# Pool-engine ordering of the start-up fills of kA, kB and v_sb in the fused transformer-layer kernel

A Trainium2 kernel in raw Bass, reviewed for correctness before it was run.

## The reference

~~~python
import numpy as np
import jax
import jax.numpy as jnp
def _softmax(x, axis=-1):
    return jax.nn.softmax(x, axis=axis)
def _gelu(x):
    return jax.nn.gelu(x, approximate=True)
def _silu(x):
    return jax.nn.silu(x)
def _sigmoid(x):
    return jax.nn.sigmoid(x)
def _layernorm(x, axis=-1, eps=1e-05):
    m = jnp.mean(x, axis=axis, keepdims=True)
    v = jnp.var(x, axis=axis, keepdims=True)
    return (x - m) / jnp.sqrt(v + eps)
def _scatter_add(tgt, idx, src, axis=0):
    return tgt.at[idx].add(src)
def _segment_sum(src, seg, n):
    return jax.ops.segment_sum(src, seg, n)
kernel_name = 'mk_lm_tower_d1_tok_ids768_r4_87e100'
def setup_inputs(seed: int=0):
    np.random.seed(seed)
    _w = jnp.asarray
    def _rec_inputs():
        import jax
        import jax.numpy as jnp
        _rk = jax.random.key(seed)
        x = jax.random.randint(jax.random.fold_in(_rk, 1), (8, 1024), 0, 31999, jnp.int32)
        mask_BS_i2_0 = jnp.where(jnp.ones((8, 1024), dtype=bool), 2, 0).astype(jnp.int32)
        return (x, mask_BS_i2_0)
    x, mask_BS_i2_0 = _rec_inputs()
    def _L0_tok_setup():
        import jax, jax.numpy as jnp
        import numpy as np
        VOCAB = 8000
        DIM = 192
        BATCH = 8
        SEQ = 512
        def _sinusoidal_pos(seq_len, dim):
            pos = jnp.arange(seq_len, dtype=jnp.float32)[:, None]
            ids = jnp.arange(dim, dtype=jnp.float32)[None, :]
            even_exp = jnp.floor(ids / 2.0) * 2.0 / dim
            angle = pos / jnp.power(10000.0, even_exp)
            return jnp.where(jnp.arange(dim) % 2 == 0, jnp.sin(angle), jnp.cos(angle))
        key = jax.random.key(seed)
        k1, k2, k3, k4 = jax.random.split(key, 4)
        input_tensor = jax.random.randint(k1, (BATCH, SEQ), 0, VOCAB)
        segment_label = jax.random.randint(k2, (BATCH, SEQ), 0, 3)
        token_table = jax.random.normal(k3, (VOCAB, DIM), dtype=jnp.float32) * 0.02
        segm_table = jax.random.normal(k4, (3, DIM), dtype=jnp.float32) * 0.02
        token_table = token_table.at[0].set(0.0)
        segm_table = segm_table.at[0].set(0.0)
        return {'input_tensor': input_tensor, 'segment_label': segment_label, 'token_table': token_table, 'segm_table': segm_table}
    _L0_tok_all = _L0_tok_setup()
    _L0_tok_in = {k: v for k, v in _L0_tok_all.items() if k in ('token_table', 'segm_table')}
    del _L0_tok_all
    def _L0_attn_setup():
        import jax, jax.numpy as jnp
        import numpy as np
        B, N, C = (8, 256, 192)
        H = 12
        D = C // H
        SCALE = D ** (-0.5)
        EPS = 1e-05
        def _layer_norm(x):
            mean = x.mean(-1, keepdims=True)
            var = ((x - mean) ** 2).mean(-1, keepdims=True)
            return (x - mean) / jnp.sqrt(var + EPS)
        key = jax.random.key(seed)
        k1, k2, k3 = jax.random.split(key, 3)
        x = jax.random.normal(k1, (B, N, C), dtype=jnp.float32)
        qkv_weight = jax.random.normal(k2, (3 * C, C), dtype=jnp.float32) * C ** (-0.5)
        proj_weight = jax.random.normal(k3, (C, C), dtype=jnp.float32) * C ** (-0.5)
        return {'x': x, 'qkv_weight': qkv_weight, 'proj_weight': proj_weight}
    _L0_attn_all = _L0_attn_setup()
    _L0_attn_in = {k: v for k, v in _L0_attn_all.items() if k in ('qkv_weight', 'proj_weight')}
    del _L0_attn_all
    def _L0_ffn_setup():
        import jax, jax.numpy as jnp
        import numpy as np
        QN, QP = (-8, 7)
        def round_pass(x):
            return x + jax.lax.stop_gradient(jnp.round(x) - x)
        def _quant_act(x, alpha_a):
            a = alpha_a.mean()
            return round_pass(jnp.clip(x / a, QN, QP))
        def _quant_w(w, alpha_w):
            return round_pass(jnp.clip(w / alpha_w[:, None], QN, QP))
        key = jax.random.key(seed)
        ks = jax.random.split(key, 9)
        B, S, D, H = (16, 256, 192, 768)
        def unif(k, shape):
            return jax.random.uniform(k, shape, jnp.float32, 0.02, 0.1)
        return {'x0': jax.random.normal(ks[0], (B, S, D), jnp.float32), 'w1': jax.random.normal(ks[1], (H, D), jnp.float32) * 0.02, 'b1': jax.random.normal(ks[2], (H,), jnp.float32) * 0.02, 'alpha_w1': unif(ks[3], (H,)), 'alpha_a1': unif(ks[4], (D,)), 'w2': jax.random.normal(ks[5], (D, H), jnp.float32) * 0.02, 'b2': jax.random.normal(ks[6], (D,), jnp.float32) * 0.02, 'alpha_w2': unif(ks[7], (D,)), 'alpha_a2': unif(ks[8], (H,))}
    _L0_ffn_all = _L0_ffn_setup()
    _L0_ffn_in = {k: v for k, v in _L0_ffn_all.items() if k in ('w1', 'b1', 'alpha_w1', 'alpha_a1', 'w2', 'b2', 'alpha_w2', 'alpha_a2')}
    del _L0_ffn_all
    return {'x': x, 'mask_BS_i2_0': mask_BS_i2_0, 'L0_tok_token_table': _L0_tok_in['token_table'], 'L0_tok_segm_table': _L0_tok_in['segm_table'], 'L0_attn_qkv_weight': _L0_attn_in['qkv_weight'], 'L0_attn_proj_weight': _L0_attn_in['proj_weight'], 'L0_ffn_w1': _L0_ffn_in['w1'], 'L0_ffn_b1': _L0_ffn_in['b1'], 'L0_ffn_alpha_w1': _L0_ffn_in['alpha_w1'], 'L0_ffn_alpha_a1': _L0_ffn_in['alpha_a1'], 'L0_ffn_w2': _L0_ffn_in['w2'], 'L0_ffn_b2': _L0_ffn_in['b2'], 'L0_ffn_alpha_w2': _L0_ffn_in['alpha_w2'], 'L0_ffn_alpha_a2': _L0_ffn_in['alpha_a2']}
def reference(x, mask_BS_i2_0, L0_tok_token_table, L0_tok_segm_table, L0_attn_qkv_weight, L0_attn_proj_weight, L0_ffn_w1, L0_ffn_b1, L0_ffn_alpha_w1, L0_ffn_alpha_a1, L0_ffn_w2, L0_ffn_b2, L0_ffn_alpha_w2, L0_ffn_alpha_a2):
    import jax
    import jax.numpy as jnp
    def _L0_tok_ref(input_tensor, segment_label, token_table, segm_table):
        import jax, jax.numpy as jnp
        import numpy as np
        VOCAB = 8000
        DIM = 192
        BATCH = 8
        SEQ = 512
        def _sinusoidal_pos(seq_len, dim):
            pos = jnp.arange(seq_len, dtype=jnp.float32)[:, None]
            ids = jnp.arange(dim, dtype=jnp.float32)[None, :]
            even_exp = jnp.floor(ids / 2.0) * 2.0 / dim
            angle = pos / jnp.power(10000.0, even_exp)
            return jnp.where(jnp.arange(dim) % 2 == 0, jnp.sin(angle), jnp.cos(angle))
        batch, seq = input_tensor.shape
        pos = _sinusoidal_pos(seq, token_table.shape[1])
        tokens_embed = token_table[input_tensor]
        segments_embed = segm_table[segment_label]
        return segments_embed + pos[None, :, :] + tokens_embed
    def _L0_attn_ref(x, qkv_weight, proj_weight):
        import jax, jax.numpy as jnp
        import numpy as np
        B, N, C = (8, 256, 192)
        H = 12
        D = C // H
        SCALE = D ** (-0.5)
        EPS = 1e-05
        def _layer_norm(x):
            mean = x.mean(-1, keepdims=True)
            var = ((x - mean) ** 2).mean(-1, keepdims=True)
            return (x - mean) / jnp.sqrt(var + EPS)
        Bx, Nx, Cx = x.shape
        qkv = x @ qkv_weight.T
        qkv = qkv.reshape(Bx, Nx, 3, H, D).transpose(2, 0, 3, 1, 4)
        q, k, v = (qkv[0], qkv[1], qkv[2])
        q = _layer_norm(q) * SCALE
        k = _layer_norm(k)
        attn = jnp.einsum('bhnd,bhmd->bhnm', q, k)
        attn = jax.nn.softmax(attn, axis=-1)
        out = jnp.einsum('bhnm,bhmd->bhnd', attn, v)
        out = out.transpose(0, 2, 1, 3).reshape(Bx, Nx, Cx)
        return out @ proj_weight.T
    def _L0_ffn_ref(x0, w1, b1, alpha_w1, alpha_a1, w2, b2, alpha_w2, alpha_a2):
        import jax, jax.numpy as jnp
        import numpy as np
        QN, QP = (-8, 7)
        def round_pass(x):
            return x + jax.lax.stop_gradient(jnp.round(x) - x)
        def _quant_act(x, alpha_a):
            a = alpha_a.mean()
            return round_pass(jnp.clip(x / a, QN, QP))
        def _quant_w(w, alpha_w):
            return round_pass(jnp.clip(w / alpha_w[:, None], QN, QP))
        xq = _quant_act(x0, alpha_a1)
        wq1 = _quant_w(w1, alpha_w1)
        x1 = jnp.einsum('bsd,hd->bsh', xq, wq1)
        x1 = x1 * alpha_w1 * alpha_a1.mean() + b1
        x1 = jax.nn.gelu(x1, approximate=False)
        x1 = jnp.clip(x1, -10.0, 10.0)
        hq = _quant_act(x1, alpha_a2)
        wq2 = _quant_w(w2, alpha_w2)
        x2 = jnp.einsum('bsh,dh->bsd', hq, wq2)
        x2 = x2 * alpha_w2 * alpha_a2.mean() + b2
        return x2
    h = _L0_tok_ref(x, mask_BS_i2_0, L0_tok_token_table, L0_tok_segm_table)
    h = h + _L0_attn_ref(_layernorm(h, axis=-1), L0_attn_qkv_weight, L0_attn_proj_weight)
    h = h + _L0_ffn_ref(_layernorm(h, axis=-1), L0_ffn_w1, L0_ffn_b1, L0_ffn_alpha_w1, L0_ffn_alpha_a1, L0_ffn_w2, L0_ffn_b2, L0_ffn_alpha_w2, L0_ffn_alpha_a2)
    return h
_drawn_inputs = setup_inputs
def setup_inputs(seed=0):
    import zlib
    import numpy as np
    out = dict(_drawn_inputs(seed))
    spreads = {}
    factors = {'L0_ffn_b1': 5.012,
     'L0_ffn_alpha_a2': 64.0,
     'L0_ffn_alpha_w1': 2.802,
     'L0_ffn_alpha_w2': 3.183}
    for name, (base, spread) in spreads.items():
        noise = np.random.default_rng([zlib.crc32(name.encode()), seed]).standard_normal(out[name].shape)
        drawn = base * np.exp(spread * noise) if base else spread * noise
        out[name] = jnp.asarray(drawn.astype(out[name].dtype))
    for name, factor in factors.items():
        out[name] = (out[name] * factor).astype(out[name].dtype)
    return out
~~~

## The kernel before

This version failed with a data race:

~~~text
RaceCondition: Serialization hazard (Pool instruction with Q7 core 4 writing SBUF partitions 64-79 then Pool instruction with Q7 core 0 writing SBUF partitions 64-79): the earlier instruction is Pool instruction #11 and engine Pool is only synchronized with Pool instructions through #7 when the current instruction issues; two Q7 cores both reading, or both writing, the same 16 SBUF partitions at the same time can corrupt data and hang the Pool engine (seen on trn2 hardware). Make the Pool engine wait for the earlier instruction's completion before it issues the current one.
Earlier instruction:
I-166 :  PL TensorScalarAffineSelect out=[dt.bfloat16@ident_b_set:[[128, 128], [1, 128]]] in=[R[Pool_val_1065353216_167], dt.bfloat16@ident_b_set:[[128, 128], [1, 128]]] base=0 pattern=[[-1, 128]] channel_multiplier=1 compare_op=AluOpType.not_equal fill_value=nan  update:S[ident_ready]++1
Current instruction:
I-220 :  PL Memset out=[dt.float32@kA_set+393216:[[6144, 64], [1, 3072]]] mode=Const constant=0  update:S[filled]++1
~~~

~~~python
from contextlib import ExitStack
import concourse.bass as bass
from concourse import mybir
F32 = mybir.dt.float32
F16 = mybir.dt.float16
BF16 = mybir.dt.bfloat16
I32 = mybir.dt.int32
ALU = mybir.AluOpType
ACT = mybir.ActivationFunctionType
X = mybir.AxisListType.X
P = 128
B, SEQ = 8, 1024
C = 192
H, D = 12, 16
HID = 768
TB = SEQ // P
TH = TB // 2
NQ = TH * P
HALVES = 2 * B
KC = C // 2
HB = HID // P
WB = 3 * C // KC
GH = 4
HG = H // GH
VE = D + 1
VW = H * VE + 2 * D - VE
GROUPS = 2 * H
UNITS = HG * TB
EPS = 1e-5
QN, QP = -8.0, 7.0
GELU_CLIP = 10.0
ROUND = 1.5 * 2.0 ** 23
MAGIC = float(0x5F3759DF)
QK_SCALE = 64.0
SCORE_SCALE = D ** -0.5 / QK_SCALE ** 2
ORDER = ("Y0 Y1 P0 Y2 Y3 A0 F0 A1 F1 A2 F2 A3 F3 B0 C0 B1 C1 r0 B2 C2 r1 B3 r2 C3 r3 R0 G0 G1 n0 G2 G3 n1 "
         "H0 H1 D0 H2 H3 L0 E0 D1 E1 n2 D2 E2 I0 I1 n3 D3 I2 I3 E3 X0 X1 X2 X3 X4 X5")
WORK = [(w[0], int(w[1])) for w in ORDER.split()]
JOBS = [w for w in WORK if w[0] in "ABCDEFGHIXY"]
BANKS = 3
X_UNIT = 21
LAG = {**dict.fromkeys("ABCDE", 2), **dict.fromkeys("FGHIX", -1), "Y": -2}
PER_HALF = {**dict.fromkeys("ABCDEFGHIY", TH), "X": HB}
EVACS = {"B": 2, "E": 2}
def job_half(kind, s):
    return s + LAG[kind]
def job_runs(kind, s0):
    return 0 <= job_half(kind, s0) < HALVES
def unit_work():
    units = [[] for _ in range(UNITS)]
    n = 0
    for kind, t in WORK:
        if kind == "X":
            units[X_UNIT].append((kind, t))
            continue
        units[max(n - 1, 0) // 2 if kind in "rRnLP" else n // 2].append((kind, t))
        n += kind not in "rRnLP"
    assert n <= 2 * X_UNIT
    return units
UNIT_WORK = unit_work()
def slots(u):
    work = UNIT_WORK[u]
    if u == X_UNIT:
        return work[:BANKS], work[BANKS:]
    first = [i for i, w in enumerate(work) if w in JOBS]
    cut = first[1] if len(first) > 1 else len(work)
    return work[:cut], work[cut:]
def bank_of(job):
    return JOBS.index(job) % BANKS
def job_before(job, s0):
    at = JOBS.index(job)
    for back in (0, 1):
        for other in reversed(JOBS[:at] if back == 0 else JOBS):
            if bank_of(other) == bank_of(job) and job_runs(other[0], s0 - back):
                return other, back
    return None
def layer(nc, x_tok, x_seg, tok_table, seg_table, w_qkv, w_proj, w1, b1, aw1, aa1, w2, b2, aw2, aa2,
          pos, out):
    ctx = ExitStack()
    with ctx:
        def sb(name, shape, dt=F32):
            return ctx.enter_context(nc.sbuf_tensor(name, shape, dt))
        def sem(name):
            return ctx.enter_context(nc.semaphore(name))
        h_all = sb("h_all", [P, B * TB * C])
        probs = sb("probs", [P, 2, GH, NQ])
        qT = sb("qT", [P, 2, H // 2, SEQ], F16)
        kA = sb("kA", [P, 2, H // 2, SEQ], F16)
        kB = sb("kB", [P, 2, H // 2, SEQ], F16)
        v_sb = sb("v_sb", [P, 2, TB, VW])
        hn = sb("hn", [P, TH, C])
        hT = sb("hT", [KC, TH, 2, P])
        stack = sb("stack", [P, 2, 2, H, 4, D], F16)
        o_sb = sb("o_sb", [P, HG, NQ])
        xq = sb("xq", [P, TH, C], BF16)
        xqT = sb("xqT", [KC, 2, NQ], BF16)
        gelu = sb("gelu", [P, HB, NQ])
        hq = sb("hq", [P, HB, NQ], BF16)
        o_nat, oT = hn, hT
        gelu_f = gelu[:].rearrange("p j n -> p (j n)")
        xf = gelu_f[:, 0:TH * C].rearrange("p (t c) -> p t c", c=C)
        qkn = gelu_f[:, 0:2 * C]
        y_sb = gelu_f[:, TH * C:2 * TH * C].rearrange("p (t c) -> p t c", c=C)
        sq = gelu_f[:, 2 * TH * C:4 * TH * C].rearrange("p (t c) -> p t c", c=2 * C)
        qk = hq[:].rearrange("p j n -> p (j n)").bitcast(F32).rearrange("p (t c) -> p t c", c=2 * C)
        st = sb("st", [P, TH, 6])
        mv = sb("mv", [P, TH, 2])
        va, ra, wa = sb("va", [P, TH]), sb("ra", [P, TH]), sb("wa", [P, TH])
        vq, rq, wq_ = (sb(n, [P, TH, GROUPS]) for n in ("vq", "rq", "wq_"))
        rsum = sb("rsum", [P, H])
        gate_sb = sb("gate_sb", [P, 1])
        wT = sb("wT", [KC, 2, 3 * C])
        wmean = sb("wmean", [KC, 2, GROUPS])
        wpT = sb("wpT", [KC, 2, C])
        w1T = sb("w1T", [KC, 2, HID], BF16)
        w2T = sb("w2T", [P, HB, C], BF16)
        a1, ia1, a2, ia2 = (sb(n, [P, 1]) for n in ("a1", "ia1", "a2", "ia2"))
        bound, qlo, qhi = (sb(n, [P, 1]) for n in ("bound", "qlo", "qhi"))
        aw1_sb, iaw1, s1_sb, b1_sb = (sb(n, [P, HB]) for n in ("aw1_sb", "iaw1", "s1_sb", "b1_sb"))
        aw2c, iaw2 = sb("aw2c", [KC, 2]), sb("iaw2", [KC, 2])
        s2_row, b2_row = sb("s2_row", [P, C]), sb("b2_row", [P, C])
        ident = sb("ident", [P, P])
        ident_h = sb("ident_h", [P, P], F16)
        ident_b = sb("ident_b", [P, P], BF16)
        idx_in = sb("idx_in", [P, 2, B, TB], I32)
        idx_f = sb("idx_f", [P, 2, B, TB])
        idx = sb("idx", [P, 2, B * TB], I32)
        start_f = probs[:].rearrange("p a g n -> p (a g n)")
        hq_f = hq[:].rearrange("p j n -> p (j n)")
        wq_nat = start_f[0:KC, 0:WB * C].rearrange("p (r c) -> p r c", c=C)
        wp_nat = start_f[0:KC, WB * C:(WB + 2) * C].rearrange("p (r c) -> p r c", c=C)
        aa1_in = start_f[:, (WB + 2) * C:(WB + 3) * C]
        aa2_in = start_f[:, (WB + 3) * C:(WB + 3) * C + HID]
        w1_nat = gelu_f[:, 0:HB * C].rearrange("p (j c) -> p j c", c=C)
        w2_nat = gelu_f[0:KC, HB * C:HB * C + 2 * HID].rearrange("p (r h) -> p r h", h=HID)
        w1_q = hq_f[:, 0:HB * C].rearrange("p (j c) -> p j c", c=C)
        w2_q = hq_f[0:KC, HB * C:HB * C + 2 * HID].rearrange("p (r h) -> p r h", h=HID)
        ps_s = ctx.enter_context(nc.psum_tensor("ps_s", [P, GH, NQ], F32))
        ps_o = ctx.enter_context(nc.psum_tensor("ps_o", [P, NQ], F32))
        ps_j = ctx.enter_context(nc.psum_tensor("ps_j", [P, BANKS, 512], F32))
        idx_loaded, w_loaded, aw_loaded = sem("idx_loaded"), sem("w_loaded"), sem("aw_loaded")
        pos_loaded, seg_added, tok_added = sem("pos_loaded"), sem("seg_added"), sem("tok_added")
        idx_ready, ident_ready, filled = sem("idx_ready"), sem("ident_ready"), sem("filled")
        pool_step, dve_step = sem("pool_step"), sem("dve_step")
        weights_q, weights_mm, weights_ready = sem("weights_q"), sem("weights_mm"), sem("weights_ready")
        hn_ready, stack_ready, xq_ready, hq_ready = (
            sem(n) for n in ("hn_ready", "stack_ready", "xq_ready", "hq_ready"))
        scores_mm, exp_done, heads_mm, heads_out = (
            sem(n) for n in ("scores_mm", "exp_done", "heads_mm", "heads_out"))
        out_ready, stored = sem("out_ready"), sem("stored")
        job_mm = {k: sem(f"{k}_mm") for k in PER_HALF}
        job_out = {k: sem(f"{k}_out") for k in PER_HALF}
        def nth(half, t, per):
            return half * per + (t + 1)
        def out_count(job, half):
            kind, t = job
            return (half * PER_HALF[kind] + (t + 1)) * EVACS.get(kind, 1)
        def h_tile(half, t):
            return h_all[:, bass.ds(half * (TH * C) + t * C, C)]
        def bank(job):
            return ps_j[:, bank_of(job), :]
        def bank16(job, dt):
            return ps_j[:, bank_of(job), :].bitcast(dt)
        def attends(s0):
            return 0 <= s0 < HALVES
        def halfsteps(eng, one):
            for s in range(-2, 2):
                one(s, s, s // 2)
            with eng.Fori(0, (B - 2) // 2) as turn:
                for k in range(4):
                    one(2 + k, turn * 4 + (2 + k), turn * 2 + (1 + k // 2))
            for s in range(HALVES - 2, HALVES + 2):
                one(s, s, s // 2)
        block = ctx.enter_context(nc.Block())
        @block.sync
        def _(sp):
            sp.dma_start(idx_in[:, 0], x_tok.rearrange("b (p j) -> p b j", j=TB)).then_inc(idx_loaded, 16)
            sp.dma_start(idx_in[:, 1], x_seg.rearrange("b (p j) -> p b j", j=TB)).then_inc(idx_loaded, 16)
            pos_v = pos.rearrange("(p j) c -> p (j c)", j=TB)
            def load_pos(b):
                sp.dma_start(h_all[:, b * TB * C:(b + 1) * TB * C], pos_v).then_inc(pos_loaded, 16)
                sp.wait_ge(pos_loaded, 16 * (b + 1))
            load_pos(0)
            sp.dma_start(wq_nat, w_qkv.rearrange("(r p) c -> p r c", p=KC)).then_inc(w_loaded, 16)
            sp.dma_start(wp_nat, w_proj.rearrange("(r p) c -> p r c", p=KC)).then_inc(w_loaded, 16)
            sp.dma_start(w1_nat, w1.rearrange("(p j) c -> p j c", j=HB)).then_inc(w_loaded, 16)
            sp.dma_start(w2_nat, w2.rearrange("(p r) h -> p r h", r=2)).then_inc(w_loaded, 16)
            for b in range(1, B):
                load_pos(b)
            def one(s0, s, b):
                if not job_runs("Y", s0):
                    return
                y = job_half("Y", s)
                sp.wait_ge(out_ready, nth(y, 0, 1))
                sp.dma_start(out_rows[:, bass.ds(b - 1, 1), s0 % 2 * TH * C:(s0 % 2 + 1) * TH * C],
                             h_all[:, bass.ds(y * (TH * C), TH * C)]).then_inc(stored, 16)
            out_rows = out.rearrange("b (p j) c -> p b (j c)", j=TB)
            halfsteps(sp, one)
            sp.wait_ge(stored, 16 * HALVES)
        @block.gpsimd
        def _(pool):
            def gather(table, which, b, done):
                for j in range(TB):
                    t = b * TB + j
                    nc.gpsimd.indirect_dma_start(
                        out=h_all[:, t * C:(t + 1) * C], out_offset=None, in_=table,
                        in_offset=bass.IndirectOffsetOnAxis(ap=idx[:, which, t:t + 1], axis=0),
                        compute_op=ALU.add).then_inc(done, 16)
            for m in (ident, ident_h, ident_b):
                nc.gpsimd.memset(m[:], 0.0).then_inc(pool_step, 1)
            for n, m in enumerate((ident, ident_h, ident_b)):
                pool.wait_ge(pool_step, n + 1)
                nc.gpsimd.affine_select(out=m[:], in_=m[:], compare_op=ALU.not_equal, fill=1.0, base=0,
                                        pattern=[[-1, P]], channel_multiplier=1).then_inc(ident_ready, 1)
            pool.wait_ge(idx_ready, 1)
            for b in range(B):
                pool.wait_ge(pos_loaded, 16 * (b + 1))
                gather(seg_table, 1, b, seg_added)
                pool.wait_ge(seg_added, 16 * TB * (b + 1))
                if b:
                    pool.wait_ge(tok_added, 16 * TB * b)
                gather(tok_table, 0, b, tok_added)
                if b < 2:
                    nc.gpsimd.memset(kA[P // 2:P, b].bitcast(F32), 0.0).then_inc(filled, 1)
                    nc.gpsimd.memset(kB[0:P // 2, b].bitcast(F32), 0.0).then_inc(filled, 1)
                    nc.gpsimd.memset(v_sb[:, b], 1.0).then_inc(filled, 1)
            def one(s0, s, b):
                if not job_runs("Y", s0):
                    return
                y = job_half("Y", s)
                pool.wait_ge(job_out["Y"], nth(y, TH - 1, TH))
                nc.gpsimd.tensor_tensor(y_sb, y_sb, b2_row[:].unsqueeze(1).broadcast_to([P, TH, C]),
                                        ALU.add).then_inc(pool_step, 1)
                pool.wait_ge(pool_step, y + 4)
                hv = h_all[:, bass.ds(y * (TH * C), TH * C)]
                nc.gpsimd.tensor_tensor(hv, hv, gelu_f[:, TH * C:2 * TH * C],
                                        ALU.add).then_inc(out_ready, 1)
            halfsteps(pool, one)
        @block.scalar
        def _(act):
            act.dma_start(aa1_in, aa1.unsqueeze(0).broadcast_to([P, C])).then_inc(aw_loaded, 16)
            act.dma_start(aa2_in, aa2.unsqueeze(0).broadcast_to([P, HID])).then_inc(aw_loaded, 16)
            act.dma_start(aw1_sb[:], aw1.rearrange("(p j) -> p j", j=HB)).then_inc(aw_loaded, 16)
            act.dma_start(b1_sb[:], b1.rearrange("(p j) -> p j", j=HB)).then_inc(aw_loaded, 16)
            act.dma_start(aw2c[:], aw2.rearrange("(p r) -> p r", r=2)).then_inc(aw_loaded, 16)
            act.dma_start(s2_row[:], aw2.unsqueeze(0).broadcast_to([P, C])).then_inc(aw_loaded, 16)
            act.dma_start(b2_row[:], b2.unsqueeze(0).broadcast_to([P, C])).then_inc(aw_loaded, 16)
            act.wait_ge(weights_ready, 1)
            def qk_out(s0, s, t):
                half = job_half("B", s)
                act.wait_ge(job_mm["B"], nth(half, t, TH))
                if job_half("B", s0) >= 1:
                    act.wait_ge(stack_ready, nth(half - 1, t, TH))
                if t == 0 and job_runs("X", s0 - 1):
                    act.wait_ge(hq_ready, nth(job_half("X", s - 1), HB - 1, HB))
                src = bank(("B", t))[:, 0:2 * C]
                nc.scalar.activation(qk[:, t], src, ACT.Copy).then_inc(job_out["B"], 1)
                nc.scalar.activation(sq[:, t], src, ACT.Square).then_inc(job_out["B"], 1)
            def v_out(s0, s, t):
                p0 = job_half("C", s0)
                act.wait_ge(job_mm["C"], nth(job_half("C", s), t, TH))
                nc.scalar.activation(v_sb[:, p0 // 2 % 2, p0 % 2 * TH + t, 0:H * VE].rearrange("p (h e) -> p h e", e=VE)[:, :, 0:D],
                                     bank(("C", t))[:, 0:C].rearrange("p (h d) -> p h d", d=D),
                                     ACT.Copy).then_inc(job_out["C"], 1)
            def gelu_out(s0, s, j):
                half = job_half("X", s)
                act.wait_ge(job_mm["X"], nth(half, j, HB))
                if j == 0 and job_runs("Y", s0):
                    act.wait_ge(out_ready, nth(job_half("Y", s), 0, 1))
                nc.scalar.activation(gelu[:, j], bank(("X", j)), ACT.Gelu, bias=b1_sb[:, j:j + 1],
                                     scale=s1_sb[:, j:j + 1]).then_inc(job_out["X"], 1)
            def exps(s0, s, u, pair):
                act.wait_ge(scores_mm, 2 * UNITS * s + (2 * u + pair + 1))
                nc.scalar.activation(probs[:, u % 2, 2 * pair:2 * pair + 2], ps_s[:, 2 * pair:2 * pair + 2],
                                     ACT.Exp, scale=SCORE_SCALE).then_inc(exp_done, 1)
            def one(s0, s, b):
                for u in range(UNITS):
                    work = slots(u)
                    if u == X_UNIT and job_runs("X", s0):
                        for j in range(HB):
                            gelu_out(s0, s, j)
                    for pair in range(2):
                        if attends(s0):
                            exps(s0, s, u, pair)
                        for kind, t in work[pair]:
                            if kind == "B" and job_runs("B", s0):
                                qk_out(s0, s, t)
                            if kind == "C" and job_runs("C", s0):
                                v_out(s0, s, t)
            halfsteps(act, one)
        @block.vector
        def _(dve):
            steps = {"done": 0, "turns": 0}
            def link(ins):
                steps["done"] += 1
                ins.then_inc(dve_step, 1)
                dve.wait_ge(dve_step, steps["turns"] + steps["done"])
            ts = nc.vector.tensor_scalar
            tt = nc.vector.tensor_tensor
            stt = nc.vector.scalar_tensor_tensor
            def rsqrt(y, v, w):
                link(ts(w.bitcast(I32), v.bitcast(I32), 1, None, ALU.logical_shift_right))
                link(ts(y.bitcast(I32), w.bitcast(I32), -1.0, MAGIC, ALU.mult, ALU.add))
                for _ in range(3):
                    link(stt(out=w, in0=y, scalar=-0.5, in1=y, op0=ALU.mult, op1=ALU.mult))
                    link(tt(w, w, v, ALU.mult))
                    link(stt(out=y, in0=w, scalar=1.5, in1=y, op0=ALU.add, op1=ALU.mult))
            def gate():
                nc.vector.memset(gate_sb[:], 0.0)
            def norm_stats(half):
                gate()
                for t in range(TH):
                    last = nc.vector.bn_stats(st[:, t], h_tile(half, t))
                link(last)
                gate()
                for t in range(TH):
                    last = nc.vector.bn_aggr(mv[:, t], st[:, t])
                link(last)
                link(ts(va[:], mv[:, :, 1], EPS, None, ALU.add))
                rsqrt(ra[:], va[:], wa[:])
            def first_norm(p0, p):
                if not 0 <= p0 < HALVES:
                    return
                b = p0 // 2
                dve.wait_ge(tok_added, (p - p0 % 2 + 2) * (TB * 8))
                norm_stats(p)
                if p0:
                    dve.wait_ge(job_mm["A"], nth(p - 1, TH - 1, TH))
                for t in range(TH):
                    ts(hn[:, t], h_tile(p, t), mv[:, t, 0:1], ra[:, t:t + 1],
                       ALU.subtract, ALU.mult).then_inc(hn_ready, 1)
            def quantise(dst, src, tmp, lo, hi):
                link(ts(tmp, src, lo, hi, ALU.max, ALU.min))
                return ts(dst, tmp, ROUND, -ROUND, ALU.add, ALU.add)
            def copy_out(job, half, dst, src):
                dve.wait_ge(job_mm[job[0]], nth(half, job[1], PER_HALF[job[0]]))
                nc.vector.tensor_copy(dst, src).then_inc(job_out[job[0]], 1)
            def squares_sum(s0, s, t):
                half = job_half("B", s)
                dve.wait_ge(job_out["B"], out_count(("B", t), half))
                link(nc.vector.tensor_reduce(vq[:, t], sq[:, t].rearrange("p (g d) -> p g d", d=D), X, ALU.add))
            def qk_rsqrt():
                link(ts(vq[:], vq[:], 1.0 / (D * QK_SCALE ** 2), EPS / QK_SCALE ** 2, ALU.mult, ALU.add))
                rsqrt(rq[:], vq[:], wq_[:])
            def split_qk(s0, s, t):
                half, h0 = job_half("D", s), job_half("D", s0)
                g = lambda a: a.rearrange("p (g d) -> p g d", d=D)
                link(tt(g(qkn), g(qk[:, t]), rq[:, t].unsqueeze(2).broadcast_to([P, GROUPS, D]), ALU.mult))
                if TH * h0 + t >= 2:
                    dve.wait_ge(job_mm["E"], half * TH + (t - 1))
                for n, (hi, lo) in enumerate((((0, 2, 1), (2, 4, 1)), ((0, 4, 2), (1, 4, 2)))):
                    src = qkn[:, n * C:(n + 1) * C].rearrange("p (h d) -> p h d", d=D)
                    src = src.unsqueeze(2).broadcast_to([P, H, 2, D])
                    part = stack[:, t % 2, n]
                    high = part[:, :, hi[0]:hi[1]:hi[2], :]
                    nc.vector.tensor_copy(high, src).then_inc(dve_step, 1)
                    steps["done"] += 1
                dve.wait_ge(dve_step, steps["turns"] + steps["done"])
                for n, (hi, lo) in enumerate((((0, 2, 1), (2, 4, 1)), ((0, 4, 2), (1, 4, 2)))):
                    src = qkn[:, n * C:(n + 1) * C].rearrange("p (h d) -> p h d", d=D)
                    src = src.unsqueeze(2).broadcast_to([P, H, 2, D])
                    part = stack[:, t % 2, n]
                    high = part[:, :, hi[0]:hi[1]:hi[2], :]
                    last = tt(part[:, :, lo[0]:lo[1]:lo[2], :], src, high, ALU.subtract)
                last.then_inc(stack_ready, 1)
            def head_outputs(s0, s, group):
                dve.wait_ge(heads_mm, UNITS * s + TB * (group + 1))
                nc.vector.tensor_copy(o_sb[:, group], ps_o[:]).then_inc(heads_out, 1)
            def second_norm(s0, s):
                half = job_half("I", s)
                norm_stats(half)
                link(ts(ra[:], ra[:], ia1[:], None, ALU.mult))
                for t in range(TH):
                    last = ts(xf[:, t], h_tile(half, t), mv[:, t, 0:1], ra[:, t:t + 1],
                              ALU.subtract, ALU.mult)
                link(last)
                quantise(xq[:], xf, xf, QN, QP).then_inc(xq_ready, 1)
            def job_result(s0, s, kind, t):
                if not job_runs(kind, s0):
                    return
                half, h0 = job_half(kind, s), job_half(kind, s0)
                job = (kind, t)
                ps = bank(job)
                tile = h0 % 2 * TH + t
                par = h0 // 2 % 2
                if kind == "A":
                    copy_out(job, half, hT[:, t], ps[0:KC, 0:2 * P].rearrange("p (k n) -> p k n", k=2))
                if kind == "D":
                    copy_out(job, half, qT[:, par, :, tile * P:(tile + 1) * P],
                             bank16(job, F16)[:, 0:HB * P].rearrange("p (i n) -> p i n", n=P))
                if kind == "E":
                    for lo, dst in ((0, kA), (P // 2, kB)):
                        copy_out(job, half, dst[lo:lo + P // 2, par, :, tile * P:(tile + 1) * P],
                                 bank16(job, F16)[lo:lo + P // 2, 0:HB * P].rearrange("p (i n) -> p i n", n=P))
                if kind == "F":
                    dve.wait_ge(job_mm["F"], nth(half, t, TH))
                    heads = ps[:, 0:H * 2 * D].rearrange("p (h e) -> p h e", e=2 * D)
                    link(nc.vector.reciprocal(rsum[:], heads[:, :, D]))
                    tt(o_nat[:, t].rearrange("p (h d) -> p h d", d=D), heads[:, :, 0:D],
                       rsum[:].unsqueeze(2).broadcast_to([P, H, D]), ALU.mult).then_inc(job_out["F"], 1)
                if kind == "G":
                    copy_out(job, half, oT[:, t], ps[0:KC, 0:2 * P].rearrange("p (k n) -> p k n", k=2))
                if kind == "H":
                    dve.wait_ge(job_mm["H"], nth(half, t, TH))
                    tt(h_tile(half, t), ps[:, 0:C], h_tile(half, t), ALU.add).then_inc(job_out["H"], 1)
                    if t == TH - 1:
                        dve.wait_ge(job_out["H"], nth(half, t, TH))
                if kind == "I":
                    copy_out(job, half, xqT[:, :, t * P:(t + 1) * P],
                             bank16(job, BF16)[0:KC, 0:2 * P].rearrange("p (k n) -> p k n", k=2))
                if kind == "X":
                    dve.wait_ge(job_out["X"], nth(half, t, HB))
                    link(ts(gelu[:, t], gelu[:, t], ia2[:], qlo[:], ALU.mult, ALU.max))
                    link(ts(gelu[:, t], gelu[:, t], qhi[:], ROUND, ALU.min, ALU.add))
                    ts(hq[:, t], gelu[:, t], ROUND, None, ALU.subtract).then_inc(hq_ready, 1)
                if kind == "Y":
                    dve.wait_ge(job_mm["Y"], nth(half, t, TH))
                    if h0 >= 1 and t == 0:
                        dve.wait_ge(out_ready, nth(half - 1, 0, 1))
                    tt(y_sb[:, t], ps[:, 0:C], s2_row[:], ALU.mult).then_inc(job_out["Y"], 1)
            def start():
                dve.wait_ge(idx_loaded, 32)
                for w, rows in ((0, tok_table.shape[0]), (1, seg_table.shape[0])):
                    link(ts(idx_f[:, w], idx_in[:, w], 0.0, float(rows), ALU.is_lt, ALU.mult))
                    link(tt(idx_f[:, w], idx_f[:, w], idx_in[:, w], ALU.add))
                    last = ts(idx[:, w], idx_f[:, w].rearrange("p b j -> p (b j)"), 0.0, float(rows - 1),
                              ALU.max, ALU.min)
                last.then_inc(idx_ready, 1)
                dve.wait_ge(aw_loaded, 16 * 7)
                for a, ia, src, n in ((a1, ia1, aa1_in, C), (a2, ia2, aa2_in, HID)):
                    link(nc.vector.tensor_reduce(a[:], src, X, ALU.add))
                    link(ts(a[:], a[:], 1.0 / n, None, ALU.mult))
                    link(nc.vector.reciprocal(ia[:], a[:]))
                link(ts(bound[:], ia2[:], -GELU_CLIP, None, ALU.mult))
                link(stt(out=bound[:], in0=ia2[:], scalar=GELU_CLIP, in1=bound[:], op0=ALU.mult, op1=ALU.max))
                link(ts(qhi[:], bound[:], QP, None, ALU.min))
                link(ts(qlo[:], bound[:], -1.0, QN, ALU.mult, ALU.max))
                link(ts(s1_sb[:], aw1_sb[:], a1[:], None, ALU.mult))
                link(ts(s2_row[:], s2_row[:], a2[:], None, ALU.mult))
                link(nc.vector.reciprocal(iaw1[:], aw1_sb[:]))
                link(nc.vector.reciprocal(iaw2[:], aw2c[:]))
                dve.wait_ge(w_loaded, 16 * 4)
                for nat, q, ia, n in ((w1_nat, w1_q, iaw1, HB), (w2_nat, w2_q, iaw2, 2)):
                    for j in range(n):
                        last = ts(nat[:, j], nat[:, j], ia[:, j:j + 1], None, ALU.mult)
                    link(last)
                    quantise(q, nat, nat, QN, QP).then_inc(weights_q, 1)
                dve.wait_ge(weights_mm, 1)
                for k in range(2):
                    last = nc.vector.tensor_copy(wT[:, k, 0:2 * C], ps_j[0:KC, k, 0:2 * C])
                last = nc.vector.tensor_copy(wT[:, :, 2 * C:3 * C],
                                             ps_j[0:KC, 2, 0:2 * C].rearrange("p (k c) -> p k c", k=2))
                link(last)
                nc.vector.tensor_copy(wpT[:], ps_o[0:KC, 0:2 * C].rearrange("p (k c) -> p k c", k=2))
                for k in range(2):
                    g = wT[:, k, 0:2 * C].rearrange("p (g d) -> p g d", d=D)
                    link(nc.vector.tensor_reduce(wmean[:, k], g, X, ALU.add))
                    link(ts(wmean[:, k], wmean[:, k], -1.0 / D, None, ALU.mult))
                    link(tt(g, g, wmean[:, k].unsqueeze(2).broadcast_to([KC, GROUPS, D]), ALU.add))
                dve.wait_ge(weights_mm, 2)
                for k in range(2):
                    nc.vector.tensor_copy(w1T[:, k], ps_s[0:KC, k].bitcast(BF16)[:, 0:HID])
                for lo, n in ((0, 4), (4, 2)):
                    for j in range(n):
                        last = nc.vector.tensor_copy(
                            w2T[:, lo + j].rearrange("p (c r) -> p c r", r=2),
                            ps_s[:, 2 + lo // 4].bitcast(BF16)[:, j * C:(j + 1) * C].rearrange("p (r c) -> p c r", r=2))
                link(last)
                dve.wait_ge(filled, 6)
                nc.vector.tensor_copy(a1[:], a1[:]).then_inc(weights_ready, 1)
            def one(s0, s):
                for u in range(UNITS):
                    for n, work in enumerate(slots(u)):
                        if n == 1 and u % TB == 0:
                            if u == 0 and attends(s0 - 1):
                                head_outputs(s0 - 1, s - 1, HG - 1)
                            elif u and attends(s0):
                                head_outputs(s0, s, u // TB - 1)
                        for kind, t in work:
                            if kind == "r" and job_runs("B", s0):
                                squares_sum(s0, s, t)
                            elif kind == "R" and job_runs("B", s0):
                                qk_rsqrt()
                            elif kind == "n" and job_runs("D", s0):
                                split_qk(s0, s, t)
                            elif kind == "L" and job_runs("I", s0):
                                second_norm(s0, s)
                            elif kind == "P":
                                first_norm(s0 + 2, s + 2)
                            elif kind in job_out:
                                job_result(s0, s, kind, t)
            start()
            for s in range(-2, 2):
                one(s, s)
            before = steps["done"]
            with dve.Fori(0, (B - 2) // 2) as turn:
                steps["turns"] = turn * LINKS_PER_TURN
                for k in range(4):
                    one(2 + k, turn * 4 + (2 + k))
            assert steps["done"] - before == LINKS_PER_TURN, steps["done"] - before
            steps["turns"] = ((B - 2) // 2 - 1) * LINKS_PER_TURN
            for s in range(HALVES - 2, HALVES + 2):
                one(s, s)
        @block.tensor
        def _(pe):
            mm = nc.tensor.matmul
            def start():
                pe.wait_ge(ident_ready, 3)
                pe.wait_ge(w_loaded, 16 * 4)
                for k in range(2):
                    cols = slice(k * KC, (k + 1) * KC)
                    for r in range(4):
                        nc.tensor.transpose(ps_j[0:KC, k, r * KC:(r + 1) * KC], wq_nat[:, r, cols], ident[0:KC, 0:KC])
                    for r in range(2):
                        nc.tensor.transpose(ps_j[0:KC, 2, k * C + r * KC:k * C + (r + 1) * KC],
                                            wq_nat[:, 4 + r, cols], ident[0:KC, 0:KC])
                    for r in range(2):
                        last = nc.tensor.transpose(ps_o[0:KC, k * C + r * KC:k * C + (r + 1) * KC],
                                                   wp_nat[:, r, cols], ident[0:KC, 0:KC])
                last.then_inc(weights_mm, 1)
                pe.wait_ge(weights_q, 2)
                for k in range(2):
                    for j in range(HB):
                        nc.tensor.transpose(ps_s[0:KC, k].bitcast(BF16)[:, j * P:(j + 1) * P],
                                            w1_q[:, j, k * KC:(k + 1) * KC], ident_b[:])
                for j in range(HB):
                    for r in range(2):
                        at = j % 4 * C + r * KC
                        last = nc.tensor.transpose(ps_s[:, 2 + j // 4].bitcast(BF16)[:, at:at + KC],
                                                   w2_q[:, r, j::HB], ident_b[0:KC, 0:KC])
                last.then_inc(weights_mm, 1)
                pe.wait_ge(weights_ready, 1)
            def scores(s0, s, u):
                par, nh = s0 // 2 % 2, s0 % 2
                group, m = divmod(u, TB)
                if u == 0 and nh == 0:
                    pe.wait_ge(job_out["D"], (s + 2) * TH)
                    pe.wait_ge(job_out["E"], (s + 2) * TH * 2)
                for j in range(GH):
                    if j % 2 == 0 and (u or attends(s0 - 1)):
                        pe.wait_ge(exp_done, 2 * UNITS * s + (2 * u - 1 + j // 2))
                    head = GH * group + j
                    k = kA if head % 2 == 0 else kB
                    last = mm(ps_s[:, j], k[:, par, head // 2, m * P:(m + 1) * P],
                              qT[:, par, head // 2, nh * NQ:(nh + 1) * NQ], start=True, stop=True)
                    if j % 2:
                        last.then_inc(scores_mm, 1)
            def heads(s0, s, u):
                par = s0 // 2 % 2
                group, m = divmod(u, TB)
                if u == 0 and s0 % 2 == 0:
                    pe.wait_ge(job_out["C"], (s + 2) * TH)
                if m == 0 and (group or attends(s0 - 1)):
                    pe.wait_ge(heads_out, HG * s + group)
                pe.wait_ge(exp_done, 2 * UNITS * s + (2 * u + 2))
                for j in range(GH):
                    last = mm(ps_o[32 * j:32 * j + 2 * D, :], v_sb[:, par, m, (GH * group + j) * VE:(GH * group + j) * VE + 2 * D],
                              probs[:, u % 2, j], start=(m == 0), stop=(m == TB - 1))
                last.then_inc(heads_mm, 1)
            def job(s0, s, kind, t):
                if not job_runs(kind, s0):
                    return
                half, h0 = job_half(kind, s), job_half(kind, s0)
                prior = job_before((kind, t), s0)
                if prior:
                    (pk, pt), back = prior
                    pe.wait_ge(job_out[pk], out_count((pk, pt), job_half(pk, s - back)))
                ps = bank((kind, t))
                if kind == "A":
                    pe.wait_ge(hn_ready, nth(half, t, TH))
                    for k in range(2):
                        last = nc.tensor.transpose(ps[0:KC, k * P:(k + 1) * P], hn[:, t, k * KC:(k + 1) * KC], ident[:])
                if kind == "B":
                    pe.wait_ge(job_out["A"], nth(half, t, TH))
                if kind in "BC":
                    lo, hi = (0, 2 * C) if kind == "B" else (2 * C, 3 * C)
                    for k in range(2):
                        last = mm(ps[:, 0:hi - lo], hT[:, t, k], wT[:, k, lo:hi], start=(k == 0), stop=(k == 1))
                if kind in "DE":
                    pe.wait_ge(stack_ready, nth(half, t, TH))
                    for i in range(H // 2):
                        src = stack[:, t % 2, "DE".index(kind), 2 * i:2 * i + 2].rearrange("p h a d -> p (h a d)")
                        last = nc.tensor.transpose(bank16((kind, t), F16)[:, i * P:(i + 1) * P], src, ident_h[:])
                if kind == "F":
                    if t == 0:
                        pe.wait_ge(heads_out, nth(half, HG - 1, HG))
                    for g in range(HG):
                        last = nc.tensor.transpose(ps[:, g * P:(g + 1) * P], o_sb[:, g, t * P:(t + 1) * P], ident[:])
                if kind == "G":
                    pe.wait_ge(job_out["F"], nth(half, t, TH))
                    for k in range(2):
                        last = nc.tensor.transpose(ps[0:KC, k * P:(k + 1) * P], o_nat[:, t, k * KC:(k + 1) * KC], ident[:])
                if kind == "H":
                    pe.wait_ge(job_out["G"], nth(half, t, TH))
                    for k in range(2):
                        last = mm(ps[:, 0:C], oT[:, t, k], wpT[:, k], start=(k == 0), stop=(k == 1))
                if kind == "I":
                    if t == 0:
                        pe.wait_ge(xq_ready, nth(half, 0, 1))
                    for k in range(2):
                        last = nc.tensor.transpose(bank16((kind, t), BF16)[0:KC, k * P:(k + 1) * P],
                                                   xq[:, t, k * KC:(k + 1) * KC], ident_b[:])
                if kind == "X":
                    if t == 0:
                        pe.wait_ge(job_out["I"], nth(half, TH - 1, TH))
                    for k in range(2):
                        last = mm(ps, w1T[:, k, t * P:(t + 1) * P], xqT[:, k], start=(k == 0), stop=(k == 1))
                if kind == "Y":
                    if t == 0:
                        pe.wait_ge(hq_ready, nth(half, HB - 1, HB))
                    for j in range(HB):
                        last = mm(ps[:, 0:C], hq[:, j, t * P:(t + 1) * P], w2T[:, j], start=(j == 0), stop=(j == HB - 1))
                last.then_inc(job_mm[kind], 1)
            def one(s0, s, b):
                for u in range(UNITS):
                    first, second = slots(u)
                    if u == X_UNIT:
                        for kind, t in first:
                            job(s0, s, kind, t)
                        first = []
                    if attends(s0):
                        scores(s0, s, u)
                    for kind, t in first:
                        if kind in job_mm:
                            job(s0, s, kind, t)
                    if u and attends(s0):
                        heads(s0, s, u - 1)
                    elif not u and attends(s0 - 1):
                        heads(s0 - 1, s - 1, UNITS - 1)
                    for kind, t in second:
                        if kind in job_mm:
                            job(s0, s, kind, t)
            start()
            halfsteps(pe, one)
LINKS_PER_TURN = 4 * 75
_INS = ['x', 'mask_BS_i2_0', 'L0_tok_token_table', 'L0_tok_segm_table', 'L0_attn_qkv_weight',
        'L0_attn_proj_weight', 'L0_ffn_w1', 'L0_ffn_b1', 'L0_ffn_alpha_w1', 'L0_ffn_alpha_a1',
        'L0_ffn_w2', 'L0_ffn_b2', 'L0_ffn_alpha_w2', 'L0_ffn_alpha_a2']
def positions():
    import numpy as np
    at = np.arange(SEQ, dtype=np.float32)[:, None]
    ids = np.arange(C, dtype=np.float32)[None, :]
    even_exp = np.floor(ids / np.float32(2.0)) * np.float32(2.0) / np.float32(C)
    angle = at / np.power(np.float32(10000.0), even_exp)
    return np.where(np.arange(C) % 2 == 0, np.sin(angle), np.cos(angle)).astype(np.float32)
def kernel(**inputs):
    import numpy as np
    import concourse.bacc as bacc
    from concourse.bass_utils import run_bass_kernel_spmd
    nc = bacc.Bacc("TRN2", target_bir_lowering=False, num_devices=1)
    arrays, args = {}, []
    for name, a in [(n, inputs[n]) for n in _INS] + [("positions", positions())]:
        a = np.ascontiguousarray(a)
        arrays[f"in_{name}"] = a
        args.append(nc.dram_tensor(f"in_{name}", a.shape, mybir.dt.from_np(a.dtype), kind="ExternalInput").ap())
    out = nc.dram_tensor("out", (B, SEQ, C), F32, kind="ExternalOutput").ap()
    layer(nc, *args, out)
    r = run_bass_kernel_spmd(nc, [arrays], core_ids=[0])
    return r.results[0]["out"]
~~~

## The change

The start-up fills zero the unused halves of `kA` and `kB` and set `v_sb` to ones on the Pool engine, between the embedding gathers of the first two batches. Some fills start at partition 64 and others at partition 0, so different Q7 cores serve the same partitions. The change makes Pool wait for each earlier fill, and for the identity construction, before it issues the next one. The rest of the layer's pipeline is unchanged.

~~~diff
--- before.py
+++ after.py
@@ -220,10 +220,16 @@
                 if b:
                     pool.wait_ge(tok_added, 16 * TB * b)
                 gather(tok_table, 0, b, tok_added)
                 if b < 2:
+                    if b == 0:
+                        pool.wait_ge(ident_ready, 3)
+                    else:
+                        pool.wait_ge(filled, 3 * b)
                     nc.gpsimd.memset(kA[P // 2:P, b].bitcast(F32), 0.0).then_inc(filled, 1)
+                    pool.wait_ge(filled, 3 * b + 1)
                     nc.gpsimd.memset(kB[0:P // 2, b].bitcast(F32), 0.0).then_inc(filled, 1)
+                    pool.wait_ge(filled, 3 * b + 2)
                     nc.gpsimd.memset(v_sb[:, b], 1.0).then_inc(filled, 1)
             def one(s0, s, b):
                 if not job_runs("Y", s0):
                     return
~~~

## The check

The check is the build for the chip, then a run in the instruction-level simulator with its race detector on. The run must end, and the outputs must be finite and agree with the reference within bounds. The ways it can end:

A. it passes
B. a data race: two accesses to the same memory (SBUF, PSUM or DRAM) that nothing orders, a PSUM bank conflict among them
C. a semaphore race: a wait that different increments can meet, or an increment or clear that is not ordered with a wait and can change what the wait sees
D. deadlock or hang: instructions wait on each other for ever, whether the build finds the cycle, the simulator stops, or the run times out
E. NaN or inf turns up in an output or on the way
F. wrong values: finite, but they differ from the reference by more than the check allows
G. a read of memory that was never written or still holds another tile's data, or an access out of bounds
H. the build refuses the kernel: no space, an operand or instruction that the hardware rules do not allow, or a check of the builder such as low-precision accumulation
I. the chip stops the program with an error

## The review, before the run

**Pool fills, the reported hazard.** The tool message shows that cores are assigned by channel: a fill of `kA[P // 2:P, b]` has core 0 on partitions 64-79, where a 128-partition instruction uses core 4. The Trainium skill's GPSIMD page says consecutive Pool instructions are no barrier between Q7 cores, so a change of start partition that puts different cores on the same 16 partitions, both reading or both writing, needs a wait.
- b=0: `ident_ready` reaches 3 only after all three `affine_select`s, so `pool.wait_ge(ident_ready, 3)` covers #11. `kA` raises `filled` to 1, `kB` waits for 1 and raises it to 2, and `v_sb` waits for 2 and raises it to 3.
- b=1: the waits are 3, 4 and 5, and the final value is 6, which matches `dve.wait_ge(filled, 6)`. The `v_sb` fill of b=0 (core 4 on 64-79) is therefore complete before `kA` of b=1 (core 0 on 64-79).
- Only Pool raises `filled` and `ident_ready`, in order. No new wait depends on another engine, so there is no cycle.

**Other Pool work.** The old run issued the b=0 gathers after unsynchronised `affine_select`s without complaint, so gathers after `v_sb` are the same case. The later `tensor_tensor`s all cover 128 partitions from 0, which keeps the same cores. `pool.wait_ge(pool_step, y + 4)` counts three memsets plus y+1 adds. The last `v_sb` fill reaches Pool's adds through `filled`, `weights_ready` and `job_out["Y"]`.

**Gathers.** Each batch waits for its position load, then for `seg_added` at 128(b+1), before the token gather. Token gathers of batch b wait for `tok_added` at 128b, so DVE's threshold of 128(b+1) is unambiguous.

**PSUM.** ps_s, ps_o and ps_j take 4+1+3 = 8 banks. `job_before` waits for the last running job in the same bank, with B and E counted twice. At `s0=2` its look-back step is 1, where Y does not run. X5, X3 and X4 are still the last users of banks 0, 1 and 2, so later turns agree.

**Aliases over `gelu` and `hq`.**
- ACT writes `qk`/`sq` after `job_mm["B"]` (behind Y on PE), after `stack_ready`, and at t=0 after `hq_ready` of the previous X.
- ACT's Gelu follows X, which follows I's evacuation, which follows every DVE use of `qkn`/`xf`. It also waits for `out_ready` before covering `y_sb`.

**A doubtful place.** In job Y, `if h0 >= 1 and t == 0` is false for `s0=2` in every turn, although the real half is 4 or 8 in turns 1 and 2. The direct wait on Pool is missing there. It is closed transitively: in the preceding step `gelu_out` waits for that step's `out_ready`, and DVE then waits for `job_out["X"]`.

**hn/o_nat and hT/oT.** F_t follows A_t on PE. DVE has waited for G and H before the next step overwrites either buffer. In the first steps, where G and H do not run, D's evacuation proves that B and C are done.

**Attention.** The waits on `exp_done` (2u-1, 2u, then 2u+2), `heads_out` (3s+group), the D/C counts at (s+2)·4 and the E count at (s+2)·8 all match their increments. At u=21 ACT does all six Gelus first. PE needs only exps through unit 20 (42) to reach X3, and X3 needs Gelu 0, so there is no deadlock.

**Loops.** Steps -2..1, three turns of four, and 14..17 make 20. Parities repeat every four steps. The link count per turn is asserted at 300, and the old version already built.

**Numerics.** Scores are bounded near 4 after the q/k norm, so exp needs no maximum. Indices are clamped. The clip and round constants match the reference. Zero halves and ones are written before `weights_ready`, so no uninitialised read was found.

**Least trusted.** DVE write-after-read without a wait, such as `qkn` rewritten by n1 right after n0 when G does not run (s = -2), or `rsum` in the tail. An in-order engine should cover this. Everything after the old stopping point is also unproved by the earlier run.

Chances: A 78%, B 10%, C 2%, D 2%, E 1%, F 3%, G 2%, H 1%, I 1%.

Forecast: A

## The result

The version failed with a data race.

~~~text
RaceCondition: Single-core race (core 0)
WRITE(gelu) without proper synchronization with prior op READ(gelu) which is DVE instruction #101, but this WRITE is only synchronized with DVE instructions through #100.
Prior Instruction I-2461 : DVE TensorTensor wait:S[dve_step]>=63 out=[dt.float16@stack_set+32:[[3072, 128], [64, 12], [1, 32]]] in=[dt.float32@gelu_set:[[3072, 128], [16, 12], [0, 2], [1, 16]], dt.float16@stack_set:[[3072, 128], [64, 12], [1, 32]]] op=AluOpType.subtract 
Current Instruction I-2463 : DVE TensorTensor out=[dt.float32@gelu_set:[[3072, 128], [1, 384]]] in=[dt.float32@hq_set+384:[[1536, 128], [1, 384]], dt.float32@rq_set+24:[[96, 128], [1, 24], [0, 16]]] op=AluOpType.mult  update:S[dve_step]++1
~~~

## The repair

A later version passed the same check. Against the failing version:

~~~diff
--- before.py
+++ after.py
@@ -351,6 +351,10 @@
             def split_qk(s0, s, t):
                 half, h0 = job_half("D", s), job_half("D", s0)
                 g = lambda a: a.rearrange("p (g d) -> p g d", d=D)
+                if TH * h0 + t:
+                    dve.wait_ge(stack_ready, half * TH + t)
+                if job_runs("I", s0):
+                    dve.wait_ge(xq_ready, nth(job_half("I", s), 0, 1) - (WORK.index(("n", t)) < WORK.index(("L", 0))))
                 link(tt(g(qkn), g(qk[:, t]), rq[:, t].unsqueeze(2).broadcast_to([P, GROUPS, D]), ALU.mult))
                 if TH * h0 + t >= 2:
                     dve.wait_ge(job_mm["E"], half * TH + (t - 1))
@@ -401,6 +405,8 @@
                 if kind == "F":
                     dve.wait_ge(job_mm["F"], nth(half, t, TH))
                     heads = ps[:, 0:H * 2 * D].rearrange("p (h e) -> p h e", e=2 * D)
+                    if h0 or t:
+                        dve.wait_ge(job_out["F"], half * TH + t)
                     link(nc.vector.reciprocal(rsum[:], heads[:, :, D]))
                     tt(o_nat[:, t].rearrange("p (h d) -> p h d", d=D), heads[:, :, 0:D],
                        rsum[:].unsqueeze(2).broadcast_to([P, H, D]), ALU.mult).then_inc(job_out["F"], 1)
~~~

## Which parts matter

Each of these was run through the same check:

- only the part of the repair at lines 354 to 354 (from `link(tt(g(qkn), g(qk[:, t]), rq[:, t].unsqueeze(2).broadcast_to([P, GR`) of the failing version: failed with a data race ("RaceCondition: Single-core race (core 0) / WRITE(rsum) without proper synchronization with prior op READ(rsum) which is DVE instruction #317, but this WRITE is only synchronized with DVE instructions through #316. / Prior Instruction I-2858 : DVE TensorTensor wait:S[dve_step]>=171 out=[dt.float32@hn_set:[[768, 128], [1, 192]]] in=[dt.float32@ps_j_set+1024:[[1536, 128], [32, 12], [1, 16]], dt.float32@rsum_set:[[12, 128], [1, 12], [0, 16]]] op=AluOpType.mult  update:S[F_out]++1")
- only the part of the repair at lines 404 to 404 (from `link(nc.vector.reciprocal(rsum[:], heads[:, :, D]))`) of the failing version: failed with a data race, as before

## Why

The change to Pool is not at fault. The Pool hazard is gone, and the run now stops at an older fault on the Vector engine.

`split_qk` starts by writing a single shared scratch, `qkn = gelu_f[:, 0:2 * C]`:

`link(tt(g(qkn), g(qk[:, t]), ...))`

It ends with two subtractions that read `qkn` and write `stack`. Only the second is signalled, by `last.then_inc(stack_ready, 1)`, and between `n0` and `n1` no DVE wait reaches that increment. `link` puts its wait after the instruction it is given, so `n1` issues its write to `qkn` with nothing ordering it behind those reads. Later pairs of calls have a D result between them, which waits on PE work that itself waited on `stack_ready`.

The message can be counted out:
- `start()` makes 30 links.
- Step s = -2 adds 14 in `first_norm`, 4 in `squares_sum` and 12 in `qk_rsqrt`, which gives 60.
- `n0` adds its multiply (61) and two `tensor_copy`s (63), then waits for 63.

I-2461 carries `wait:S[dve_step]>=63` and writes `stack_set+32`, so it is the first subtraction of `n0` in that step. I-2463 reads `hq_set+384` and `rq_set+24`, which are `qk[:, 1]` and `rq[:, 1]`, so it is the multiply of `n1`. The last thing DVE had waited for was the pair of copies. That fits "through #100", with the subtraction as #101.

G2 and G3 stand between `n0` and `n1` in `ORDER`. In steps where they run they do not help by this trace. On PE they wait for F results and for earlier bank users, none of which depends on `stack_ready` from `n0`.

The repair line that removes the reported race is `dve.wait_ge(stack_ready, half * TH + t)`. That count is the number of `split_qk` calls already made, so the previous call's last subtraction must have completed. With only the first hunk, the run moved on to `rsum`. The hunk was run whole, but at s = -2 its `xq_ready` wait is not issued, because `job_runs("I", s0)` is false.

The second hunk cures the same fault in job F. `link(nc.vector.reciprocal(rsum[:], ...))` overwrites `rsum` while the previous F's multiply, signalled on `job_out["F"]`, is unwaited. The count 171 places that multiply in F0 at s = 1: 156 links to the end of s = 0, 14 for the norm, 1 for the reciprocal. The next write of `rsum` is F1's reciprocal. With only this hunk the check failed as before, so both hunks are needed.

The `xq_ready` wait is tested by no partial run. The first-hunk-only run stopped in job F at s = 1, before the first `L0` and the split calls of that step. By the code it closes a third hazard. `second_norm` ends with an unwaited read of `xf`, which shares its bytes with `qkn`. Then `n2` writes `qkn`, and the E0, D1 and E1 results between them wait on PE work that does not depend on that read. Whether the check fails without this line was not run.

All three are waits for completion of the reading instruction, so they supply real order and do not hide the accesses from the checker.

## On a chip

Nothing shown settles this. The Trainium skill's page "VectorE: DVE Perf Modes" measures stale results for a same-engine read-after-write with no wait and says one intervening op removes them. Here it is a write after a read, which no page measures. The second subtraction stands between the reported pair, but it reads `qkn` too and at s = -2 is directly followed by the write. Harm on a chip is neither shown nor excluded.

## The review in hindsight

The review named the cause and chose another letter. Its "Least trusted" paragraph lists "`qkn` rewritten by n1 right after n0 when G does not run (s = -2)" and also `rsum`, the next failure. It then closed both with "An in-order engine should cover this", which was assumed without a line of code, and left B at 10%.

The code gave reason to doubt that assumption, although the waits named here guard reads after writes. `link` makes DVE wait for its own `dve_step`, job H makes DVE wait for its own `job_out["H"]`, and `split_qk` waits after its two copies. The tool message in hand had also just refused two instructions of one engine, though on account of Pool's separate Q7 cores. Asking which DVE wait covers the increment on `stack_ready` would have found none before `n1`.

The scope was also too narrow. `rsum` fails between F0 and F1 at s = 1, not only in the tail, because the A1 copy between them raises a semaphore that DVE does not wait for. The `xf`/`qkn` overlap around `L0` was treated only against ACT's Gelu. The Pool trace was right: the Pool race did not return.

## What to carry to other kernels

Under this check, program order on the Vector engine does not by itself order a write behind an earlier read, so each reused scratch needs a wait that reaches its last reader's completion, or an explicit drain. For helpers that link every step except the last, look at what the next call overwrites first, and check whether anything waited on the semaphore that the last step raised. An instruction in between does not count by itself: some wait or explicit drain before the overwrite must cover that reader's completion. When a repair clears the first race of a run, treat all code after the old stopping point as unchecked.
